# A change to a kernel

A Trainium2 kernel in raw Bass. Each change is traced through the code before it is run; then its result is given, and at the end why.

## The inputs

From the reference program:

~~~python
kernel_name = 'mk_xattn_ffn_d1_seqx_r4_b34ea5'
~~~

The reference program's inputs, by name, type and shape:

~~~text
x: float32 [8, 256, 256]
ctx_1024: float32 [8, 77, 256]
L0_xattn_ln_gamma: float32 [256]
L0_xattn_ln_beta: float32 [256]
L0_xattn_w_q: float32 [256, 1024]
L0_xattn_w_kv: float32 [256, 2048]
L0_xattn_w_out: float32 [1024, 256]
L0_xattn_b_out: float32 [256]
L0_xattn_gate: float32 [1]
L0_ffn_w_gate: int32 [768, 256]
L0_ffn_w_up: int32 [768, 256]
L0_ffn_w_down: int32 [256, 768]
~~~

## The kernel

This version passes the check below. Parts that the changes do not touch are left out, as marked.

~~~python
from contextlib import ExitStack
import concourse.bass as bass
from concourse import mybir
F32 = mybir.dt.float32
F32R = mybir.dt.float32r
I32 = mybir.dt.int32
ACT = mybir.ActivationFunctionType
ALU = mybir.AluOpType
AXIS_X = mybir.AxisListType.X
P = 128
BANK = 512
HEADS = 16
EPS = 1e-5
RSQRT_SEED = 0x5F3759DF
HOISTED = 2
MISC_BANKS = (6, 7, 3)
SCORE_BANKS = (0, 1, 2)
LAST_BANKS = (1, 2, 4, 5, 0, 7)
LAST_X1T_BANKS = (0, 6)
LAST_DOWN_BANKS = (3, 6)
PE_ORDER = "T0 S2 T1 X1T S3 V0 XT G0 G1 G2 T2 G3 S0 T3 G4 G5 V1 S1 O0 O1 D0 D1".split()
DVE_ORDER = "LN1 M2 LN Z2 X1 M3 O0 H0 Z3 H1 H2 M0 H3 H4 O1 Z0 H5 M1 R0 Z1 R1 AG Y0 Y1".split()
ACT_ORDER = "Ta C0 C1 E2 X1 O0 X WO t0 t1 E3 t2 h0 C2 Tb t3 h1 C3 h2 t4 E0 h3 O1 h4 t5 h5 E1".split()
POOL_ORDER = "P2 Ta X h0 P3 B WO h1 h2 h3 h4 Tb P0 h5 P1 XS2".split()
SP_ORDER = "RES V LN WD OUT".split()
PE_END = "O0.7 O1.7 xa D0.7 ga0 ga1 ga2 ga3 ga4 ga5 xb D1.7 gb0 gb1 gb2 gb3 gb4 gb5 da db".split()
ACT_END = "xa ta0 ta1 ha0 ta2 ha1 ta3 ha2 ta4 ha3 ta5 xb ha4 tb0 ha5 tb1 hb0 tb2 hb1 tb3 hb2 tb4 hb3 tb5 hb4 hb5".split()
DVE_END = ("R0.7 na0 na1 na2 na3 na4 na5 na6 na7 na8 na9 na10 na11 la R1.7 xa nb0 nb1 nb2 Y0.7 nb3 nb4 Ha0 nb5 nb6 Ha1 nb7 nb8 Ha2 "
           "nb9 nb10 nb11 lb Ha3 Ha4 xb Ha5 Hb0 Y1.7 Hb1 Hb2 Hb3 Hb4 Hb5 ya yb").split()
POOL_END = "ha0 ha1 ha2 ha3 ha4 ha5 hb0 hb1 hb2 hb3 hb4 hb5".split()
PE_START = "v0 XT v1 v2 v3 S0 v4 FL S1 v5 v6 v7 v8 v9".split()
ACT_START = "Ta X v0 v1 v2 v3 Tb v4 E0 v5 TG E1 v6 v7 v8 v9".split()
DVE_START = "LN B0 B1 B2 BC M0 BR s4 M1 Z0 Z1 s5 s6 s7 BI".split()
POOL_START = "XS F0 F1 F2 Ta X Tb P0 P1".split()
ACT_TS = "1 3 5 6 8 10 12 13 15".split()
STATS_AFTER = "k2 w0 w1 k3 k4 w2 t2 t3".split()
V_BANKS = (4, 5, None, 2, 3, 4, 5, 4, 3, None)
FIRST_X = 4
CTX_FIRST = 3
WARM_UP = (8, 2)
EXACT = 4096.0
QUANT = 1.0 / 127.0
def xattn_ffn_kernel(nc, x, ctx_in, ln_gamma, ln_beta, w_q, w_kv, w_out, b_out, gate,
                     w_gate, w_up, w_down, out):
    B, S, D = x.shape
    K = ctx_in.shape[1]
    INNER = w_q.shape[1]
    DH = INNER // HEADS
    HID = w_gate.shape[0]
    DC = D // P
    NT = S // P
    IC = INNER // P
    FC = HID // P
    HK = HEADS * K
    HG = HEADS // 2
    HB = HG // 2
    CR = B * K
    RC = (CR + P - 1) // P
    HALF = B // 2
    HC = HALF * K
    SCALE = DH ** -0.5
    NU = 2 * NT
    GK = HG * K
    BK = HB * K
    Q = NT * P
    WP = 4
    WK_AT = (0, 1, 2, 4, 6, IC)
    VS = 4
    LN_STEPS = 2 + 9
    X_STEPS = 4 + 12
    assert HB * K <= BANK and DC == 2 and NT == 2 and 2 * DH == P and RC == VS + 1 and K <= P
    x_dram = x.rearrange("b (t p) d -> p b t d", p=P)
    out_dram = out.rearrange("b (t p) d -> p b t d", p=P)
    ctx_rows = ctx_in.rearrange("b k d -> (b k) d")
    v_scratch = nc.dram_tensor("v_scratch", (CR, INNER), F32, kind="Internal").ap()
    whole, weights_in, parts_in, before_loop = ExitStack(), ExitStack(), ExitStack(), ExitStack()
    with whole:
        def sem(name):
            return whole.enter_context(nc.semaphore(name))
        def sb(name, shape, dt=F32, where=whole):
            return where.enter_context(nc.sbuf_tensor(name, shape, dt))
        wo_hi = sb("wo_hi", [P, IC, D], F32R)
        wo_lo = sb("wo_lo", [P, IC, D], F32R)
        wv_hi = wo_hi[:].rearrange("p i d -> p (i d)").rearrange("p (c n) -> p c n", c=DC)
        wv_lo = wo_lo[:].rearrange("p i d -> p (i d)").rearrange("p (c n) -> p c n", c=DC)
        ident = sb("ident", [P, P])
        gamma = sb("gamma", [P, DC])
        beta = sb("beta", [P, DC])
        tgate = sb("tgate", [P, 1])
        bias = sb("bias", [P, D])
        consts = sb("consts", [P, 3, B * NT])
        mean1 = sb("mean1", [P, B * NT])
        rstd1 = sb("rstd1", [P, B * NT])
        largest = sb("largest", [P, 3])
        largest_row = sb("largest_row", [P, 1])
        largest_of_all = sb("largest_of_all", [1, 1])
        inexact = sb("inexact", [1, 1], I32)
        x_ln = sb("x_ln", [P, NT, D])
        x_hat = sb("x_hat", [P, NT, D])
        with weights_in:
            wv_raw = sb("wv_raw", [P, DC, INNER], where=weights_in)
            with ExitStack() as until_t:
                wqt_hi = sb("wqt_hi", [P, IC, D], F32R, where=until_t)
            wo_raw = sb("wo_raw", [P, IC, D], where=weights_in)
            stats1 = sb("stats1", [P, 2, 6], where=weights_in)
            mv1 = sb("mv1", [P, B * NT, 2], where=weights_in)
            var1 = sb("var1", [P, B * NT], where=weights_in)
            half1 = sb("half1", [P, B * NT], where=weights_in)
            tmp1 = sb("tmp1", [P, B * NT], where=weights_in)
        wg = sb("wg", [P, DC, HID], F32R)
        wu = sb("wu", [P, DC, HID], F32R)
        wd = sb("wd", [P, FC, D], F32R)
        with parts_in:
            ctx_raw = sb("ctx_raw", [P, RC, D], where=parts_in)
            wk_raw = sb("wk_raw", [P, DC, INNER], where=parts_in)
            wk_hi = sb("wk_hi", [P, DC, INNER], F32R, where=parts_in)
            wk_lo = sb("wk_lo", [P, DC, INNER], F32R, where=parts_in)
            wq_raw = sb("wq_raw", [P, DC, INNER], where=parts_in)
        t_all = sb("t_all", [P, DC, B, HK])
        with before_loop:
            wqt_lo = sb("wqt_lo", [P, IC, D], F32R, where=before_loop)
            kt_hi = sb("kt_hi", [P, IC, CR], F32R, where=before_loop)
            kt_lo = sb("kt_lo", [P, IC, CR], F32R, where=before_loop)
            sb("gap", [P, 160 + 2 * IC * D], where=before_loop)
            wg_raw = sb("wg_raw", [P, FC, D], where=before_loop)
            wu_raw = sb("wu_raw", [P, FC, D], where=before_loop)
            wd_raw = sb("wd_raw", [P, DC, HID], where=before_loop)
            ct_hi = sb("ct_hi", [P, DC, CR], F32R, where=before_loop)
            ct_lo = sb("ct_lo", [P, DC, CR], F32R, where=before_loop)
        t_hi = sb("t_hi", [P, DC, HK], F32R)
        t_lo = sb("t_lo", [P, DC, HK], F32R)
        xn = sb("xn", [P, DC, Q])
        xn_hi = sb("xn_hi", [P, DC, Q], F32R)
        xn_lo = sb("xn_lo", [P, DC, Q], F32R)
        probs = sb("probs", [P, NU, GK])
        top = sb("top", [P, NU, HG])
        total = sb("total", [P, NU, HG])
        v = sb("v", [K, INNER])
        with ExitStack() as after_t:
            v_out = sb("v_out", [P, VS, INNER], where=after_t)
            x_rooms = sb("x_rooms", [P, 4 * NT, D], where=after_t)
        pt = sb("pt", [K, HG, Q])
        o_hi = sb("o_hi", [P, IC, Q], F32R)
        o_lo = sb("o_lo", [P, IC, Q], F32R)
        with ExitStack() as raw_read:
            wu_t = sb("wu_t", [P, DC, HID], where=raw_read)
            wd_t = sb("wd_t", [P, FC, D], where=raw_read)
        h_hi = sb("h_hi", [P, FC, Q], F32R)
        h_lo = sb("h_lo", [P, FC, Q], F32R)
        x1_hat = sb("x1_hat", [P, NT, D])
        x2_hi = sb("x2_hi", [P, DC, Q], F32R)
        x2_lo = sb("x2_lo", [P, DC, Q], F32R)
        with ExitStack() as v_made:
            sb("slot", [P, NT, D], where=v_made)
            wg_t = sb("wg_t", [P, DC, HID], where=v_made)
        stream = sb("stream", [P, 2, NT, D])
        tanh_g = sb("tanh_g", [P, 2, Q])
        hid = sb("hid", [P, 2, Q])
        stats = sb("stats", [P, NT, 6])
        mv = sb("mv", [P, NT, 2])
        var_eps = sb("var_eps", [P, NT])
        rstd = sb("rstd", [P, NT])
        tmp = sb("tmp", [P, NT])
        spare = sb("spare", [P, 1])
        ps = whole.enter_context(nc.psum_tensor("ps", [P, 8, BANK], F32))
        ps_p = ps[:, 4:6, :]
        s_in = {n: sem(f"in_{n}") for n in "wq wv wo wg wu wd small".split()}
        s_ctx = [sem("in_ctx_first"), sem("in_ctx_rest")]
# ... lines 169 to 184 left out
        xln_in, xres_in, v_in, y_out = sem("xln_in"), sem("xres_in"), sem("v_in"), sem("y_out")
        scores_done, pt_done, pv_done = sem("scores_done"), sem("pt_done"), sem("pv_done")
        xt_done, x2t_done, gu_done = sem("xt_done"), sem("x2t_done"), sem("gu_done")
        down_done, proj_done = sem("down_done"), sem("proj_done")
        max_done, sub_done, sum_done, rec_done = sem("max_done"), sem("sub_done"), sem("sum_done"), sem("rec_done")
        olo_done, x2lo_done, gated, hid_done = sem("olo_done"), sem("x2lo_done"), sem("gated"), sem("hid_done")
        x1_done, stat_done, ln_step, x1hat_done = sem("x1_done"), sem("stat_done"), sem("ln_step"), sem("x1hat_done")
        aggr_done, spare_cleared = sem("aggr_done"), sem("spare_cleared")
        consts_set = sem("consts_set")
        xhat_done, y_done = sem("xhat_done"), sem("y_done")
        exp_done, pt_copied, ohi_done = sem("exp_done"), sem("pt_copied"), sem("ohi_done")
        thi_done, tanh_done, hhi_done = sem("thi_done"), sem("tanh_done"), sem("hhi_done")
        x2hi_done, xn_done, xnhi_done = sem("x2hi_done"), sem("xn_done"), sem("xnhi_done")
# ... lines 198 to 201 left out
        def last_user(b, name):
# ... lines 203 to 219 left out
            return None
        def wait(eng, s, value):
            if isinstance(value, int) and value <= 0:
                return
            eng.wait_ge(s, value)
# ... lines 225 to 253 left out
        def job_of(token):
            if token[0] == "v":
                return first_v + int(token[1:])
# ... lines 257 to 264 left out
        holder, before = {}, []
# ... lines 266 to 268 left out
        def evacuated(eng, n):
            if n in by_act:
                eng.wait_ge(s_act, by_act[n])
            if n in by_dve:
                eng.wait_ge(s_dve, by_dve[n])
        def residual_of(b, ago=0):
            return stream[:, (b + ago) % 2]
        def x_room(b):
            return x_ln[:] if b == 0 else x_rooms[:, (b - 1) % 4 * NT:((b - 1) % 4 + 1) * NT, :]
        def score_bank(b, u, r):
            return SCORE_BANKS[(2 * NU * b + 2 * u + r) % len(SCORE_BANKS)]
        def last(b):
            return isinstance(b, int) and b == B
        def hid_of(b, f):
            return t_all[:, 0, f, 0:Q] if last(b) else hid[:, f % 2, :]
        def tanh_of(b, f):
            return t_all[:, 1, f, 0:Q] if last(b) else tanh_g[:, f % 2, :]
        def gate_up_psum(b, f):
            return ps[:, LAST_BANKS[f], :] if last(b) else ps[:, bank[f"G{f}"], :]
        def tile(t):
            return slice(t * P, (t + 1) * P)
        def count_in_tile(t, f):
            return FC * (B - 1) + FC * t + f + 1
        def down_psum(b, t):
            return ps[:, LAST_DOWN_BANKS[t] if last(b) else bank[f"D{t}"], 0:D]
        def x1t_psum(t):
            return ps[:, LAST_X1T_BANKS[t], 0:DC * P].rearrange("p (c q) -> p c q", c=DC)
        def rows(r):
            return min(P, CR - r * P)
        def psum_of(n):
            j, b = jobs[n], banks_of(n)[0]
            if j[0] == "ctx":
                return ps[:, b, 0:DC * P].rearrange("p (c r) -> p c r", c=DC)[:, :, 0:rows(j[1])]
            if j[0] == "v":
                return ps[0:rows(j[1]), b, :]
            if j[0] == "k":
                return ps[:, b:b + 2, 0:HC]
            if j[0] == "t":
                return ps[:, b:b + 2, 0:HC].rearrange("p e (b k) -> p e b k", k=K)
            return ps[:, b, :].rearrange("p (c r) -> p c r", c=2)
        def v_slot(r):
            return r if r < VS else VS - 2
        def target(n):
            j = jobs[n]
            if j[0] == "v":
                return v_out[0:rows(j[1]), v_slot(j[1]), j[2] * BANK:(j[2] + 1) * BANK]
            if j[0] == "wg":
                return wg_t[:, :, j[1] * 2 * P:(j[1] + 1) * 2 * P]
            if j[0] == "wu":
                return wu_t[:, :, j[1] * 2 * P:(j[1] + 1) * 2 * P]
            if j[0] == "wd":
                return wd_t[:, 2 * j[1]:2 * j[1] + 2, :]
            return t_all[:, j[3], j[2] * HALF:(j[2] + 1) * HALF,
                         2 * j[1] * K:2 * (j[1] + 1) * K].rearrange("p b (e k) -> p e b k", e=2)
        def parts(n):
            j = jobs[n]
            if j[0] == "ctx":
                cols = slice(j[1] * P, j[1] * P + rows(j[1]))
                return [(psum_of(n), ct_hi[:, :, cols], ct_lo[:, :, cols])]
            if j[0] == "k":
                return [(psum_of(n), kt_hi[:, j[1], :].rearrange("p (n c) -> p n c", n=2),
                         kt_lo[:, j[1], :].rearrange("p (n c) -> p n c", n=2))]
            pairs = slice(2 * j[1], 2 * j[1] + 2)
            return [(psum_of(n), wqt_hi[:, pairs, :], wqt_lo[:, pairs, :])]
        def rsqrt(step, r, v, half, tmp):
            tt = nc.gpsimd.tensor_tensor
            n = v.shape[1]
            step(tt(half, v, consts[:, 1, 0:n], ALU.mult))
            step(nc.gpsimd.tensor_scalar(r.bitcast(I32), v.bitcast(I32), -0.5, RSQRT_SEED, ALU.mult, ALU.add))
            for _ in range(3):
                step(tt(tmp, r, r, ALU.mult))
                step(tt(tmp, tmp, half, ALU.mult))
                step(tt(tmp, tmp, consts[:, 2, 0:n], ALU.add))
                step(tt(r, tmp, r, ALU.mult))
        def start(order, stages):
            for name in order:
                part, fn, *args = stages.get(name, (None, None))
                if part == "start":
                    fn(*args)
                elif part == "next":
                    fn(0, *args)
                else:
                    stages["job"](job_of(name))
        def finish(order, stages):
            for token in order:
                name, _, b = token.partition(".")
                part, fn, *args = stages[name]
                if b:
                    fn(int(b), *args)
                else:
                    fn(*args)
# ... lines 360 to 374 left out
        def first_round(order, stages):
            body(order, stages, 0, ffn=False)
        def other_rounds(order, stages, later=()):
            for b in range(1, B - 1):
                body(order, stages, b)
            body(order, stages, B - 1, nxt=False, later=later)
        block = whole.enter_context(nc.Block())
        @block.sync
        def _(sp):
            def weights_in_place(i):
                if i == 1:
                    sp.wait_ge(s_wol, 1)
                if i == 2:
                    sp.wait_ge(s_ln, 2 * X_STEPS)
                for f in range(FC // 2):
                    evacuated(sp, first_f + i * FC // 2 + f)
                sp.dma_start((wg, wu, wd)[i][:].bitcast(F32), (wg_t, wu_t, wd_t)[i][:]).then_inc(s_wf[i], 16)
            def load_res(b):
                if isinstance(b, int) and b == 0:
                    sp.wait_ge(s_job, last_v + 1)
                if isinstance(b, int) and b == 1:
                    sp.wait_ge(s_wf[0], 16)
                if not (isinstance(b, int) and b < 2):
                    sp.wait_ge(y_out, 16 * (b - 1))
                sp.dma_start(residual_of(b), x_dram[:, b]).then_inc(xres_in, 16)
            def load_ln(n):
                if n < B:
                    sp.wait_ge(xhat_done, NT * n)
                    sp.dma_start(x_ln[:], x_dram[:, n]).then_inc(xln_in, 16)
            def store(b):
                if last(b):
                    for t in range(NT):
                        sp.wait_ge(y_done, NT * (b - 1) + t + 1)
                        sp.dma_start(out_dram[:, b - 1, t], residual_of(b, 1)[:, t]).then_inc(y_out, 16)
                    return
                sp.wait_ge(y_done, NT * b)
                sp.dma_start(out_dram[:, b - 1], residual_of(b, 1)).then_inc(y_out, 16)
            def load_v(n):
                if isinstance(n, int) and n == 1:
                    weights_in_place(0)
                    weights_in_place(1)
                    for s in s_vrow:
                        sp.wait_ge(s, 16)
                wait(sp, pv_done, NU * n)
                sp.dma_start(v[:], v_scratch.rearrange("(b k) n -> b k n", k=K)[n]).then_inc(v_in, 16)
            w_kv_rows = w_kv.rearrange("(c p) n -> p c n", p=P)
# ... lines 421 to 429 left out
            def load_room(b):
                sp.dma_start(x_room(b), x_dram[:, b]).then_inc(s_xs[(b - 1) % 4], 16)
# ... lines 432 to 465 left out
        def _(pe):
            mm = nc.tensor.matmul
            def job(n):
# ... lines 469 to 495 left out
                if kind == "wq":
                    if j[1] == 0:
                        pe.wait_ge(s_in["wq"], 16)
                    for a in range(2):
                        i = 2 * j[1] + a
                        for c in range(DC):
                            ins = nc.tensor.transpose(o[:, a, c * P:(c + 1) * P],
                                                      wq_raw[:, c, i * P:(i + 1) * P], ident[:])
                if kind == "t":
                    i, half, c = j[1:]
                    if half == 0 and c == 0:
                        evacuated(pe, jobs.index(("k", i)))
                        evacuated(pe, jobs.index(("wq", i // 2)))
                    cols = slice(half * HC, (half + 1) * HC)
                    ws = slice(c * P, (c + 1) * P)
                    terms = ((wqt_hi, kt_hi), (wqt_lo, kt_hi), (wqt_hi, kt_lo))
                    for at, (w, k) in enumerate(terms):
                        for e in range(2):
                            ds = slice(e * DH, (e + 1) * DH)
                            ins = mm(ps[:, banks_of(n)[e], 0:HC], w[ds, i, ws], k[ds, i, cols],
                                     start=at == 0, stop=at == len(terms) - 1)
                if kind == "v":
                    if n == first_v:
                        pe.wait_ge(s_wvl, 1)
                    cols = slice(j[2] * BANK, (j[2] + 1) * BANK)
                    rs = slice(j[1] * P, j[1] * P + rows(j[1]))
                    for c in range(DC):
                        mm(o, ct_hi[:, c, rs], wv_hi[:, c, cols], start=c == 0, stop=False)
                        mm(o, ct_hi[:, c, rs], wv_lo[:, c, cols], start=False, stop=False)
                        ins = mm(o, ct_lo[:, c, rs], wv_hi[:, c, cols], start=False, stop=c == DC - 1)
                if kind in ("wg", "wu", "wd"):
# ... lines 527 to 531 left out
                    for a in range(2):
                        for c in range(2):
                            if kind == "wd":
                                f = 2 * j[1] + a
                                ins = nc.tensor.transpose(o[:, a, c * P:(c + 1) * P],
                                                          wd_raw[:, c, f * P:(f + 1) * P], ident[:])
                            else:
                                raw = wg_raw if kind == "wg" else wu_raw
                                ins = nc.tensor.transpose(o[:, c, a * P:(a + 1) * P],
                                                          raw[:, 2 * j[1] + a, c * P:(c + 1) * P], ident[:])
                ins.then_inc(s_job, 1)
            def warm_up(at, times):
                for _ in range(times):
                    mm(ps[:, at, 0:P], ident[:], ident[:], start=True, stop=True)
            def transpose_largest():
                pe.wait_ge(s_row, 1)
                pe.wait_ge(xn_done, DC)
                nc.tensor.transpose(ps[0:1, bank["XT"], 0:P], largest_row[:], ident[:]).then_inc(s_rows, 1)
            pe.wait_ge(s_ident, 1)
            warm_up(7, WARM_UP[0])
# ... lines 552 to 555 left out
            def claim(b, name):
                if isinstance(b, int) and b < 0:
                    return
                user = last_user(b, name)
                if user:
                    pe.wait_ge(*user)
            def scores(b, u):
                g, t = divmod(u, NT)
                if u == 0:
                    pe.wait_ge(xnhi_done, b + 1)
                if t == 0:
                    pe.wait_ge(thi_done, 2 * b + g + 1)
                if isinstance(b, int) and b == 0 and u == 1:
                    evacuated(pe, first_v + V_BANKS.index(SCORE_BANKS[2]))
                qs = slice(t * P, (t + 1) * P)
                for r in range(2):
                    o = ps[:, score_bank(b, u, r), 0:BK]
                    wait(pe, sub_done, 2 * NU * b + 2 * u + r + 1 - len(SCORE_BANKS))
                    cols = slice((g * HG + r * HB) * K, (g * HG + (r + 1) * HB) * K)
                    for c in range(DC):
                        mm(o, xn_hi[:, c, qs], t_hi[:, c, cols], start=c == 0, stop=False)
                    if t == 0 and r == 0:
                        pe.wait_ge(tlo_done, 2 * b + g + 1)
                    for c in range(DC):
                        mm(o, xn_hi[:, c, qs], t_lo[:, c, cols], start=False, stop=False)
                    if u == 0 and r == 0:
                        pe.wait_ge(xnlo_done, b + 1)
                    for c in range(DC):
                        ins = mm(o, xn_lo[:, c, qs], t_hi[:, c, cols], start=False, stop=c == DC - 1)
                    ins.then_inc(scores_done, 1)
            def transpose_probs(b, g, t):
                u = NT * g + t
                pe.wait_ge(probs_done, NU * b + u + 1)
                if isinstance(b, int) and b == 0 and u == 0:
                    for at in (4, 5):
                        evacuated(pe, last_v - V_BANKS[::-1].index(at))
                for q in range(2):
                    m = 2 * t + q
                    if m < 2:
                        wait(pe, olo_done, NU * b + 2 * g + m - 1)
                    else:
                        pe.wait_ge(pt_copied, 8 * b + 4 * g + m - 1)
                    for h in range(HB):
                        hh = q * HB + h
                        ins = nc.tensor.transpose(ps_p[0:K, m % 2, h * P:(h + 1) * P],
                                                  probs[:, u, hh * K:(hh + 1) * K], ident[:])
                    ins.then_inc(pt_done, 1)
            def values(b, g):
                pe.wait_ge(pt_copied, 8 * b + 4 * g + 4)
                if g == 0:
                    pe.wait_ge(v_in, 16 * (b + 1))
                for i in range(2):
                    for pair in range(2):
                        for e in range(2):
                            h = 4 * i + 2 * pair + e
                            gh = g * HG + h
                            ins = mm(ps_p[e * DH:(e + 1) * DH, i, pair * Q:(pair + 1) * Q],
                                     v[:, gh * DH:(gh + 1) * DH], pt[:, h, :], start=True, stop=True)
                    ins.then_inc(pv_done, 1)
            def transpose_x(n):
                pe.wait_ge(xhat_done, NT * (n + 1))
                if isinstance(n, int) and n == 0:
                    evacuated(pe, last_t)
                if isinstance(n, int) and n == 1:
                    pe.wait_ge(s_flag, 1)
                claim(n - 1, "XT")
                for c in range(DC):
                    for t in range(NT):
                        ins = nc.tensor.transpose(ps[:, bank["XT"], c * Q + t * P:c * Q + (t + 1) * P],
                                                  x_hat[:, t, c * P:(c + 1) * P], ident[:])
                ins.then_inc(xt_done, 1)
            def transpose_x1(b):
                pe.wait_ge(x1hat_done, NT * b)
                for c in range(DC):
                    for t in range(NT):
                        ins = nc.tensor.transpose(ps[:, bank["X1T"], c * Q + t * P:c * Q + (t + 1) * P],
                                                  x1_hat[:, t, c * P:(c + 1) * P], ident[:])
                ins.then_inc(x2t_done, 1)
            def transpose_x1_tile(t):
                pe.wait_ge(x1hat_done, NT * (B - 1) + t + 1)
                if t == 1:
                    pe.wait_ge(x1_done, NT * B)
                for c in range(DC):
                    ins = nc.tensor.transpose(x1t_psum(t)[:, c, :], x1_hat[:, t, c * P:(c + 1) * P], ident[:])
                ins.then_inc(x2t_done, 1)
            def whole(ap, general):
                return ap.bitcast(F32) if general else ap
            def gate_up(b, f, general):
# ... lines 644 to 647 left out
                claim(b, f"G{f}")
                fs = slice(f * P, (f + 1) * P)
                o = gate_up_psum(b, f)
                for w, at in ((wg, 0), (wu, Q)):
# ... lines 652 to 658 left out
            def gate_up_tile(t, f, general):
# ... lines 660 to 663 left out
                elif LAST_BANKS[f] == bank["D0"]:
                    pe.wait_ge(y_done, NT * (B - 2) + 1)
                fs = slice(f * P, (f + 1) * P)
                o = gate_up_psum(B, f)
                for w, at in ((wg, t * P), (wu, Q + t * P)):
# ... lines 669 to 675 left out
            def down_tile(t, general):
                if t == 0:
                    pe.wait_ge(y_done, NT * (B - 1))
                o = ps[:, LAST_DOWN_BANKS[t], 0:D]
                for f in range(FC):
                    pe.wait_ge(hhi_done, count_in_tile(t, f))
                    mm(o, whole(h_hi[:, f, tile(t)], general), whole(wd[:, f, :], general), start=f == 0, stop=False)
                    pe.wait_ge(hlo_done, count_in_tile(t, f))
                    ins = mm(o, whole(h_lo[:, f, tile(t)], general), whole(wd[:, f, :], general), start=False, stop=f == FC - 1)
                ins.then_inc(down_done, 1)
# ... lines 686 to 699 left out
            def project(b, t):
# ... lines 701 to 703 left out
                o = ps[:, bank[f"O{t}"], 0:D]
                ts = slice(t * P, (t + 1) * P)
                for i in range(IC):
                    if t == 0 and i % 2 == 0:
                        pe.wait_ge(ohi_done, NU * b + i // 2 + 1)
                    mm(o, o_hi[:, i, ts], wo_hi[:, i, :], start=i == 0, stop=False)
                    mm(o, o_hi[:, i, ts], wo_lo[:, i, :], start=False, stop=False)
                    if t == 0 and i % 2 == 0:
                        pe.wait_ge(olo_done, NU * b + i // 2 + 1)
                    ins = mm(o, o_lo[:, i, ts], wo_hi[:, i, :], start=False, stop=i == IC - 1)
                ins.then_inc(proj_done, 1)
            def stages_of(general):
                stages = {"X1T": ("ffn", transpose_x1), "XT": ("next", transpose_x)}
                for u in range(NU):
                    stages[f"S{u}"] = ("next" if u < HOISTED else "now", scores, u)
                    stages[f"T{u}"] = ("now", transpose_probs, u // NT, u % NT)
# ... lines 720 to 735 left out
            inexact_here = pe.value_load(inexact[0:1, 0:1])
            with pe.If(inexact_here > 0):
                first_round(PE_ORDER, stages_of(True))
                other_rounds(PE_ORDER, stages_of(True), PE_END)
                finish(PE_END, stages_of(True))
            with pe.Else():
                first_round(PE_ORDER, stages_of(False))
                other_rounds(PE_ORDER, stages_of(False), PE_END)
                finish(PE_END, stages_of(False))
        @block.scalar
        def _(act):
            def copy(n):
                act.wait_ge(s_job, n + 1)
                if n < first_t:
                    for part in parts(n):
                        ins = nc.scalar.copy(part[1], part[0])
                    ins.then_inc(s_act, 1)
                else:
                    if jobs[n][0] == "v" and jobs[n][1] == VS:
                        act.wait_ge(s_vrow[v_slot(VS)], 16)
                    nc.scalar.copy(target(n), psum_of(n)).then_inc(s_act, 1)
            def wk_part(i):
                cols = slice(WK_AT[i] * P, WK_AT[i + 1] * P)
                act.wait_ge(s_wk[WK_AT[i] * WP // IC], 16)
                nc.scalar.copy(wk_hi[:, :, cols], wk_raw[:, :, cols]).then_inc(s_wkh, 1)
            def wout_hi():
                act.wait_ge(s_in["wo"], 16)
                act.wait_ge(s_job, last_v + 1)
                nc.scalar.copy(wo_hi[:], wo_raw[:]).then_inc(s_woh, 1)
            for n in act_jobs:
                if n < first_v:
                    copy(n)
                if jobs[n] == ("ctx", 0):
                    wk_part(0)
                if jobs[n] == ("ctx", CTX_FIRST - 1):
                    wk_part(1)
                if jobs[n][0] == "k" and jobs[n][1] < 3:
                    wk_part(jobs[n][1] + 2)
            def tanh_of_gate():
                act.wait_ge(s_in["small"], 64)
                nc.scalar.activation(tgate[:], tgate[:], ACT.Tanh).then_inc(s_tgate, 1)
            def exponentials(b, u):
                act.wait_ge(sub_done, 2 * (NU * b + u + 1))
                nc.scalar.activation(probs[:, u, :], probs[:, u, :], ACT.Exp, scale=SCALE).then_inc(exp_done, 1)
            def copy_pt(b, g, t):
                for q in range(2):
                    m = 4 * g + 2 * t + q
                    act.wait_ge(pt_done, 8 * b + m + 1)
                    if t == 0 and q == 0:
                        wait(act, pv_done, NU * b + 2 * g)
                        if isinstance(b, int) and b == 0 and g == 0:
                            for row in range(RC):
                                if v_slot(row) < 2:
                                    act.wait_ge(s_vrow[row], 16)
                    nc.scalar.copy(pt[:, q * HB:(q + 1) * HB, t * P:(t + 1) * P],
                                   ps_p[0:K, m % 2, :].rearrange("k (h q) -> k h q", h=HB)).then_inc(pt_copied, 1)
            def copy_o(b, g):
                for i in range(2):
                    n = 2 * g + i
                    act.wait_ge(pv_done, NU * b + n + 1)
                    if n == 0:
                        wait(act, proj_done, NT * b)
                        if isinstance(b, int) and b == 0:
                            for row in range(RC):
                                if v_slot(row) >= 2:
                                    act.wait_ge(s_vrow[row], 16)
                    nc.scalar.copy(o_hi[:, 2 * n:2 * n + 2, :],
                                   ps_p[:, i, :].rearrange("p (i q) -> p i q", i=2)).then_inc(ohi_done, 1)
            def split_t(n, g):
                if isinstance(n, int) and n == 0:
                    act.wait_ge(s_job, last_t + 1)
                    act.wait_ge(s_dve, max(by_dve[m] for m in by_dve if m <= last_t))
                    act.wait_ge(s_act, max(by_act[m] for m in by_act if m <= last_t))
                if not (isinstance(n, int) and n == 0):
                    act.wait_ge(scores_done, 2 * (NU * (n - 1) + NT * (g + 1)))
                    act.wait_ge(tlo_done, 2 * (n - 1) + g + 1)
                nc.scalar.copy(t_hi[:, :, g * GK:(g + 1) * GK],
                               t_all[:, :, n, g * GK:(g + 1) * GK]).then_inc(thi_done, 1)
            def affine_x(n):
                act.wait_ge(xt_done, n + 1)
                if isinstance(n, int) and n == 0:
                    act.wait_ge(s_in["small"], 64)
                if not (isinstance(n, int) and n == 0):
                    act.wait_ge(xnhi_done, n)
                    act.wait_ge(xnlo_done, n)
                for c in range(DC):
                    nc.scalar.activation(xn[:, c, :], ps[:, bank["XT"], c * Q:(c + 1) * Q], ACT.Identity,
                                         scale=gamma[:, c:c + 1], bias=beta[:, c:c + 1]).then_inc(xn_done, 1)
                act.wait_ge(xn_done, DC * (n + 1))
                if not (isinstance(n, int) and n == 0):
                    act.wait_ge(scores_done, 2 * NU * n)
                nc.scalar.copy(xn_hi[:], xn[:]).then_inc(xnhi_done, 1)
            def split_x2(b):
                act.wait_ge(x2t_done, b)
                nc.scalar.copy(x2_hi[:], ps[:, bank["X1T"], :].rearrange("p (c q) -> p c q", c=DC)).then_inc(x2hi_done, 1)
            def split_x2_tile(t):
                act.wait_ge(x2t_done, B + t)
                nc.scalar.copy(x2_hi[:, :, tile(t)], x1t_psum(t)).then_inc(x2hi_done, 1)
            def tanh_tile(t, f):
                act.wait_ge(gu_done, count_in_tile(t, f))
                nc.scalar.activation(tanh_of(B, f)[:, tile(t)], gate_up_psum(B, f)[:, tile(t)], ACT.Tanh,
                                     scale=QUANT / 2).then_inc(tanh_done, 1)
            def split_h_tile(t, f):
                act.wait_ge(hid_done, count_in_tile(t, f))
                nc.scalar.copy(h_hi[:, f, tile(t)], hid_of(B, f)[:, tile(t)]).then_inc(hhi_done, 1)
            def tanh(b, f):
                act.wait_ge(gu_done, FC * (b - 1) + f + 1)
                if f >= 2:
                    act.wait_ge(gated, FC * (b - 1) + f - 1)
                nc.scalar.activation(tanh_of(b, f), gate_up_psum(b, f)[:, 0:Q], ACT.Tanh,
                                     scale=QUANT / 2).then_inc(tanh_done, 1)
            def split_h(b, f):
                if b == 1 and f == 0:
                    act.wait_ge(s_wf[2], 16)
                act.wait_ge(hid_done, FC * (b - 1) + f + 1)
                nc.scalar.copy(h_hi[:, f, :], hid_of(b, f)).then_inc(hhi_done, 1)
            stages = {"X1": ("ffn", split_x2), "X": ("next", affine_x),
                      "Ta": ("next", split_t, 0), "Tb": ("next", split_t, 1)}
            for u in range(NU):
                stages[f"E{u}"] = ("next" if u < HOISTED else "now", exponentials, u)
                stages[f"C{u}"] = ("now", copy_pt, u // NT, u % NT)
# ... lines 857 to 861 left out
            for t in range(NT):
                stages["x" + "ab"[t]] = ("start", split_x2_tile, t)
                for f in range(FC):
                    stages["t" + "ab"[t] + str(f)] = ("start", tanh_tile, t, f)
                    stages["h" + "ab"[t] + str(f)] = ("start", split_h_tile, t, f)
            stages["job"], stages["WO"], stages["TG"] = copy, ("first", wout_hi), ("start", tanh_of_gate)
            start(ACT_START, stages)
            first_round(ACT_ORDER, stages)
# ... lines 870 to 872 left out
        def _(pool):
            nc.gpsimd.memset(ident[:], 0.0).then_inc(s_ident0, 1)
            pool.wait_ge(s_ident0, 1)
            nc.gpsimd.affine_select(out=ident[:], in_=ident[:], compare_op=ALU.not_equal, fill=1.0,
                                    base=0, pattern=[[-1, P]], channel_multiplier=1).then_inc(s_ident, 1)
            for i, value in enumerate((EPS, -0.5, 1.5)):
# ... lines 879 to 889 left out
            def step(ins):
                steps[0] += 1
                ins.then_inc(s_ln, 1)
                if steps[0] % X_STEPS > 0:
                    pool.wait_ge(s_ln, steps[0])
            def x_scales(first, end):
                pool.wait_ge(consts_set, 3)
                pool.wait_ge(s_aggr, NT * end)
                at = slice(NT * first, NT * end)
                step(nc.gpsimd.tensor_copy(mean1[:, at], mv1[:, at, 0]))
                step(nc.gpsimd.tensor_scalar(var1[:, at], mv1[:, at, 1], 1.0 + EPS, EPS * EPS, ALU.mult, ALU.add))
                rsqrt(step, rstd1[:, at], var1[:, at], half1[:, at], tmp1[:, at])
                assert steps[0] % X_STEPS == 0
            def to_float(i):
                name, raw = (("wg", wg_raw), ("wu", wu_raw), ("wd", wd_raw))[i]
                pool.wait_ge(s_in[name], 16)
                nc.gpsimd.tensor_copy(raw[:], raw[:].bitcast(I32)).then_inc(s_float[i], 1)
            def wout_lo():
                pool.wait_ge(s_woh, 1)
                nc.gpsimd.tensor_tensor(wo_lo[:], wo_raw[:], wo_hi[:].bitcast(F32), ALU.subtract).then_inc(s_wol, 1)
            def normalise(b, u):
                pool.wait_ge(rec_done, NU * b + u + 1)
                p = probs[:, u, :].rearrange("p (h k) -> p h k", k=K)
                nc.gpsimd.tensor_tensor(p, p, total[:, u, :].unsqueeze(2).to_broadcast([P, HG, K]),
                                        ALU.mult).then_inc(probs_done, 1)
            def split_t(n, g):
                pool.wait_ge(thi_done, 2 * n + g + 1)
                cols = slice(g * GK, (g + 1) * GK)
                nc.gpsimd.tensor_tensor(t_lo[:, :, cols], t_all[:, :, n, cols], t_hi[:, :, cols].bitcast(F32),
                                        ALU.subtract).then_inc(tlo_done, 1)
            def split_xn(n):
                pool.wait_ge(xnhi_done, n + 1)
                nc.gpsimd.tensor_tensor(xn_lo[:], xn[:], xn_hi[:].bitcast(F32), ALU.subtract).then_inc(xnlo_done, 1)
            def split_h(b, f):
                if b == 1 and f == 0:
                    pool.wait_ge(s_wf[2], 16)
                pool.wait_ge(hhi_done, FC * (b - 1) + f + 1)
                nc.gpsimd.tensor_tensor(h_lo[:, f, :], hid_of(b, f), h_hi[:, f, :].bitcast(F32),
                                        ALU.subtract).then_inc(hlo_done, 1)
            def split_h_tile(t, f):
                pool.wait_ge(hhi_done, count_in_tile(t, f))
                nc.gpsimd.tensor_tensor(h_lo[:, f, tile(t)], hid_of(B, f)[:, tile(t)], h_hi[:, f, tile(t)].bitcast(F32),
                                        ALU.subtract).then_inc(hlo_done, 1)
            def bias_x(b):
                if isinstance(b, int) and b == 0:
                    pool.wait_ge(s_bias, 1)
                pool.wait_ge(xres_in, 16 * (b + 1))
                nc.gpsimd.tensor_tensor(residual_of(b), residual_of(b), bias[:].unsqueeze(1).to_broadcast([P, NT, D]),
                                        ALU.add).then_inc(xres_biased, 1)
# ... lines 939 to 955 left out
        def _(dve):
            def copy(n):
                dve.wait_ge(s_job, n + 1)
                if n < first_t:
                    dve.wait_ge(s_act, by_act[n])
                    for psum, hi, lo in parts(n):
                        ins = nc.vector.tensor_tensor(lo, psum, hi.bitcast(F32), ALU.subtract)
                    ins.then_inc(s_dve, 1)
                else:
                    nc.vector.tensor_copy(target(n), psum_of(n)).then_inc(s_dve, 1)
            def stat(i):
                b, t = i // NT, i % NT
                if b == 0:
                    dve.wait_ge(xln_in, 16)
                else:
                    dve.wait_ge(s_xs[(b - 1) % 4], 16 * ((b - 1) // 4 + 1))
                if i >= 2:
                    dve.wait_ge(s_aggr, i - 1)
                nc.vector.bn_stats(stats1[:, i % 2, :], x_room(b)[:, t, :]).then_inc(s_stat, 1)
                dve.wait_ge(s_stat, i + 1)
                nc.vector.bn_aggr(mv1[:, i, :], stats1[:, i % 2, :]).then_inc(s_aggr, 1)
            def stats_of(b):
                for t in range(NT):
                    stat(NT * b + t)
            def gated_bias():
                dve.wait_ge(s_tgate, 1)
                nc.vector.tensor_scalar(bias[:], bias[:], tgate[:, 0:1], None, ALU.mult).then_inc(s_bias, 1)
            def largest_weight(i):
                dve.wait_ge(s_float[i], 1)
                raw = (wg_raw, wu_raw, wd_raw)[i]
                nc.vector.tensor_reduce(largest[:, i:i + 1], raw[:].rearrange("p a b -> p (a b)"), AXIS_X, ALU.max,
                                        apply_absolute_value=True).then_inc(s_large[i], 1)
            def largest_of_partition():
                for s in s_large:
                    dve.wait_ge(s, 1)
                nc.vector.reduce_max(largest_row[:], largest[:], AXIS_X).then_inc(s_row, 1)
            def exactness():
                dve.wait_ge(s_rows, 1)
                nc.vector.reduce_max(largest_of_all[:], ps[0:1, bank["XT"], 0:P], AXIS_X).then_inc(s_flag, 1)
                dve.wait_ge(s_flag, 1)
                nc.vector.tensor_scalar(inexact[:], largest_of_all[:], EXACT, None, ALU.is_gt).then_inc(s_flag, 1)
# ... lines 997 to 1002 left out
            def maxima(b, u):
# ... lines 1004 to 1006 left out
                for r in range(2):
                    dve.wait_ge(scores_done, half + r + 1)
                    if b > 0:
                        dve.wait_ge(sub_done, half + r + 1 - 2 * NU)
                    nc.vector.reduce_max(top[:, u, heads[r]], psum[r], AXIS_X).then_inc(max_done, 1)
                if b > 0:
                    dve.wait_ge(pt_done, 8 * (b - 1) + 2 * (u + 1))
                for r in range(2):
                    dve.wait_ge(max_done, half + r + 1)
                    nc.vector.tensor_tensor(
                        probs[:, u, r * BK:(r + 1) * BK].rearrange("p (h k) -> p h k", k=K), psum[r],
                        top[:, u, heads[r]].unsqueeze(2).to_broadcast([P, HB, K]),
                        ALU.subtract).then_inc(sub_done, 1)
            def sums(b, u):
                dve.wait_ge(exp_done, NU * b + u + 1)
                if not (isinstance(b, int) and b == 0):
                    dve.wait_ge(probs_done, NU * (b - 1) + u + 1)
                nc.vector.reduce_sum(total[:, u, :], probs[:, u, :].rearrange("p (h k) -> p h k", k=K),
                                     AXIS_X).then_inc(sum_done, 1)
                dve.wait_ge(sum_done, NU * b + u + 1)
                nc.vector.reciprocal(total[:, u, :], total[:, u, :]).then_inc(rec_done, 1)
            def split_o(b, g):
                for i in range(2):
                    n = 2 * g + i
                    dve.wait_ge(ohi_done, NU * b + n + 1)
                    if n == 0:
                        wait(dve, proj_done, NT * b)
                    nc.vector.tensor_tensor(o_lo[:, 2 * n:2 * n + 2, :],
                                            ps_p[:, i, :].rearrange("p (i q) -> p i q", i=2),
                                            o_hi[:, 2 * n:2 * n + 2, :].bitcast(F32), ALU.subtract).then_inc(olo_done, 1)
            def split_x2(b):
                dve.wait_ge(x2hi_done, b)
                nc.vector.tensor_tensor(x2_lo[:], ps[:, bank["X1T"], :].rearrange("p (c q) -> p c q", c=DC),
                                        x2_hi[:].bitcast(F32), ALU.subtract).then_inc(x2lo_done, 1)
            def hidden(b, f):
                n = FC * (b - 1) + f
                dve.wait_ge(tanh_done, n + 1)
                if f >= 2:
                    dve.wait_ge(hlo_done, n - 1)
                nc.vector.scalar_tensor_tensor(hid_of(b, f), tanh_of(b, f), 1.0,
                                               gate_up_psum(b, f)[:, 0:Q], ALU.add, ALU.mult).then_inc(gated, 1)
                dve.wait_ge(gated, n + 1)
                nc.vector.tensor_tensor(hid_of(b, f), hid_of(b, f), gate_up_psum(b, f)[:, Q:2 * Q],
                                        ALU.mult).then_inc(hid_done, 1)
            def normalise_x(n):
                if n in (0, FIRST_X):
                    dve.wait_ge(s_ln, X_STEPS if n == 0 else 2 * X_STEPS)
                dve.wait_ge(xln_in, 16 * (n + 1))
                if not (isinstance(n, int) and n == 0):
                    dve.wait_ge(xt_done, n)
                for t in range(NT):
                    col = NT * n + t
                    at = slice(col, col + 1) if isinstance(n, int) else bass.ds(col, 1)
                    nc.vector.tensor_scalar(x_hat[:, t, :], x_ln[:, t, :], mean1[:, at], rstd1[:, at],
                                            ALU.subtract, ALU.mult).then_inc(xhat_done, 1)
            def result(b, t):
                dve.wait_ge(down_done, NT * (b - 1) + t + 1)
                x1 = residual_of(b, 1)[:, t, :]
                nc.vector.scalar_tensor_tensor(x1, down_psum(b, t), 0.5 * QUANT ** 3, x1, ALU.mult, ALU.add).then_inc(y_done, 1)
            def residual(b, t):
                dve.wait_ge(proj_done, NT * b + t + 1)
                if t == 0:
                    dve.wait_ge(xres_biased, b + 1)
                x1 = residual_of(b)[:, t, :]
                nc.vector.scalar_tensor_tensor(x1, ps[:, bank[f"O{t}"], 0:D], tgate[:, 0:1], x1,
                                               ALU.mult, ALU.add).then_inc(x1_done, 1)
                dve.wait_ge(x1_done, NT * b + t + 1)
                nc.vector.bn_stats(stats[:, t, :], x1).then_inc(stat_done, 1)
            def aggregate(b):
                if b == B - 1:
                    return
                dve.wait_ge(stat_done, NT * (b + 1))
                nc.vector.memset(spare[:], 0.0).then_inc(spare_cleared, 1)
                for t in range(NT):
                    nc.vector.bn_aggr(mv[:, t, :], stats[:, t, :]).then_inc(aggr_done, 1)
                norm_scale(b)
# ... lines 1083 to 1085 left out
                def step(ins):
                    done[0] += 1
                    ins.then_inc(ln_step, 1)
                    if done[0] < LN_STEPS * (b + 1):
                        dve.wait_ge(ln_step, done[0])
# ... lines 1091 to 1098 left out
            def normalise_x1(b):
                dve.wait_ge(ln_step, LN_STEPS * (b + 1))
                for t in range(NT):
                    nc.vector.tensor_scalar(x1_hat[:, t, :], residual_of(b)[:, t, :], mv[:, t, 0:1], rstd[:, t:t + 1],
                                            ALU.subtract, ALU.mult).then_inc(x1hat_done, 1)
# ... lines 1104 to 1126 left out
            def normalise_x1_tile(t):
                dve.wait_ge(ln_step, LN_STEPS * (B + t))
                nc.vector.tensor_scalar(x1_hat[:, t, :], residual_of(B, 1)[:, t, :], mv[:, t, 0:1], rstd[:, t:t + 1],
                                        ALU.subtract, ALU.mult).then_inc(x1hat_done, 1)
            def split_x2_tile(t):
                dve.wait_ge(x2hi_done, B + t)
                nc.vector.tensor_tensor(x2_lo[:, :, tile(t)], x1t_psum(t), x2_hi[:, :, tile(t)].bitcast(F32),
                                        ALU.subtract).then_inc(x2lo_done, 1)
            def hidden_tile(t, f):
                n = count_in_tile(t, f)
                h, psum = hid_of(B, f)[:, tile(t)], gate_up_psum(B, f)
                dve.wait_ge(tanh_done, n)
                nc.vector.scalar_tensor_tensor(h, tanh_of(B, f)[:, tile(t)], 1.0, psum[:, tile(t)], ALU.add,
                                               ALU.mult).then_inc(gated, 1)
                dve.wait_ge(gated, n)
                nc.vector.tensor_tensor(h, h, psum[:, Q + t * P:Q + (t + 1) * P], ALU.mult).then_inc(hid_done, 1)
# ... lines 1143 to 1174 left out
_INS = ["x", "ctx_1024", "L0_xattn_ln_gamma", "L0_xattn_ln_beta", "L0_xattn_w_q", "L0_xattn_w_kv",
        "L0_xattn_w_out", "L0_xattn_b_out", "L0_xattn_gate", "L0_ffn_w_gate", "L0_ffn_w_up", "L0_ffn_w_down"]
def kernel(**inputs):
# ... lines 1178 to 1182 left out
    for name in _INS:
        a = np.ascontiguousarray(inputs[name])
        arrays[f"in_{name}"] = a
        args.append(nc.dram_tensor(f"in_{name}", a.shape, mybir.dt.from_np(a.dtype), kind="ExternalInput").ap())
    shape = arrays["in_x"].shape
    args.append(nc.dram_tensor("out", shape, F32, kind="ExternalOutput").ap())
# ... lines 1189 to 1192 left out
~~~

## The check

Each version is built for the chip and then run in the instruction-level simulator with its race detector on. The run must end, and the outputs must be finite and agree with the reference within bounds. A version can fail by a data race, a semaphore race, a deadlock, NaN or inf, wrong values, a read of memory that it has not written, or a refusal by the build. The simulator fills memory that was never written with NaN and refuses most reads of bytes that still belong to an earlier tile.

## Change 1, to the kernel above

~~~diff
--- before.py
+++ after.py
@@ -83,6 +83,8 @@
         wo_lo = sb("wo_lo", [P, IC, D], F32R)
         wv_hi = wo_hi[:].rearrange("p i d -> p (i d)").rearrange("p (c n) -> p c n", c=DC)
         wv_lo = wo_lo[:].rearrange("p i d -> p (i d)").rearrange("p (c n) -> p c n", c=DC)
+        with ExitStack() as seen_as_f32r:
+            ident_r = sb("ident_r", [P, P], F32R, where=seen_as_f32r)
         ident = sb("ident", [P, P])
         gamma = sb("gamma", [P, DC])
         beta = sb("beta", [P, DC])
@@ -132,6 +134,8 @@
         xn = sb("xn", [P, DC, Q])
         xn_hi = sb("xn_hi", [P, DC, Q], F32R)
         xn_lo = sb("xn_lo", [P, DC, Q], F32R)
+        with ExitStack() as seen_as_f32r:
+            probs_r = sb("probs_r", [P, NU, GK], F32R, where=seen_as_f32r)
         probs = sb("probs", [P, NU, GK])
         top = sb("top", [P, NU, HG])
         total = sb("total", [P, NU, HG])
@@ -597,8 +601,8 @@
                         pe.wait_ge(pt_copied, 8 * b + 4 * g + m - 1)
                     for h in range(HB):
                         hh = q * HB + h
-                        ins = nc.tensor.transpose(ps_p[0:K, m % 2, h * P:(h + 1) * P],
-                                                  probs[:, u, hh * K:(hh + 1) * K], ident[:])
+                        ins = nc.tensor.transpose(ps_p[0:K, m % 2, h * P:(h + 1) * P].bitcast(F32R),
+                                                  probs_r[:, u, hh * K:(hh + 1) * K], ident_r[:])
                     ins.then_inc(pt_done, 1)
             def values(b, g):
                 pe.wait_ge(pt_copied, 8 * b + 4 * g + 4)
~~~

### Trace

1. The hunks in order.
 - Hunk 1 adds `ident_r`, [P, P] F32R, 512 bytes per partition. Its own `ExitStack` closes just before `ident` is allocated.
 - Hunk 2 adds `probs_r`, [P, NU, GK] F32R, in the same way, just before `probs`.
 - Hunk 3 makes `transpose_probs` read `probs_r` and `ident_r`, and bitcasts the output in banks 4 and 5 to F32R. No semaphore, wait or count changes.

2. Does the new allocation move anything or cost space? `with ExitStack() as seen_as_f32r:` ends after one line, so its bytes are released. `ident` is next, with equal shape and 4-byte elements: [P,P] is 128·4 = 512 bytes in both. `probs_r` and `probs` both hold NU·GK·4 bytes. The kernel already uses closed stacks this way: `until_t` closes after `wqt_hi` and `wo_raw` follows. Net growth is zero, and each pair shares a start address.

3. Who writes the bytes that `ident_r` names? Pool writes `nc.gpsimd.memset(ident[:], 0.0)`, then `affine_select(out=ident[:], ...)` with `.then_inc(s_ident, 1)`. PE runs `pe.wait_ge(s_ident, 1)` before its first work. The time order is closed for the bytes. All the printed writes go through `ident`; no printed line writes `ident_r`.

4. Who writes the bytes of `probs_r`? DVE `maxima` writes `probs[:, u, ...]`, ACT overwrites with Exp, and Pool multiplies with `.then_inc(probs_done, 1)`. For b=0, u=0 PE waits `probs_done` ≥ 1; for b=1, u=2 it waits NU+3 = 7; for the last b, u=3, it waits 4B. NU is 4. The completion order is therefore unchanged. Again every printed writer names `probs`, an F32 tensor, and none names `probs_r`.

5. Could the next round overwrite `probs` while PE reads it under the other name? For b > 0 `maxima` waits `pt_done >= 8 * (b - 1) + 2 * (u + 1)`. At b=1, u=0 that is 2, the two increments of transposes q=0 and q=1 for u=0. At u=3 it is 8, all of round 0. PE increments on the last transpose of each q, and the Trainium skill's TensorE page states that matmuls complete in program order. No race appears.

6. Are the operands legal by shape and type? Input, identity and output are all F32R. The PSUM page says that a transpose writes the input dtype uncast, and the output bitcast keeps this equality. At h=3 the output columns are 384 to 511, inside a bank. The slice `hh * K:(hh + 1) * K` ends at 8K = GK for hh=7, inside `probs_r`. Element size is 4 bytes, so starts stay aligned. Banks 4 and 5 are still guarded by `olo_done` and `pt_copied`.

7. Does F32R cost accuracy? Elsewhere `nc.scalar.copy(xn_hi[:], xn[:])` followed by a subtraction makes a hi and a lo part, so F32R evidently holds fewer bits than F32 when written by an engine. Here nothing rounds `probs` before the read. If the transpose moves words unchanged, the result is exact; if it rounds, the probabilities carry a small relative error. The Trainium skill does not say which for F32R, so a fault in the values is only possible.

8. Does the read under a released name satisfy the check's memory rule? Allocation order is `probs_r`, released, then `probs` over the same bytes. The first `transpose_probs(0, 0, 0)` reads `probs_r[:, 0, 0:K]`. Those bytes were last written for `probs`; `probs_r` was never filled. In the same instruction `ident_r` has the same condition against `ident`. The stated check can fail a read of memory that was never written, and it refuses most reads of bytes that still belong to an earlier tile. By address the bytes are finite and ordered; by tensor they belong to somebody else. In the passing text, the printed shared view of this kind, `wv_hi`, is built from `wo_hi[:]` itself, so its reads keep the owning name.

9. Weighing: order, bounds, space and PSUM handover close in steps 2 to 6. The open place is step 8, met at the first probability transpose of round 0 on every schedule. If ownership is kept by byte only, the read passes and the remaining risk is the rounding of step 7 or a dtype refusal by the builder. The forecast is a refused read through `probs_r` or `ident_r`, with moderate confidence.

Verdict before the run: it reads memory that it has not written, or goes out of bounds (chance of passing: 42 in 100).

### Result

The version read memory that it had not written, or went out of bounds.

~~~text
RuntimeError: Attempt to read data for sbuf tensor ident_r (id: 8) accessed memory that's potentially conflicting with
  - ident (line 81, 
~~~

## Trying a fix

Step 8 found this: the read named is of `ident_r` (id 8), the bytes conflict with `ident`, given with line 81 before the message is cut. `probs_r` is read in the same way, under a released name. Both reads are to take the owning tensor's name with F32R only as a view, so both aliases go.

~~~diff
--- before.py
+++ after.py
@@ -84,6 +84,4 @@
         wv_hi = wo_hi[:].rearrange("p i d -> p (i d)").rearrange("p (c n) -> p c n", c=DC)
         wv_lo = wo_lo[:].rearrange("p i d -> p (i d)").rearrange("p (c n) -> p c n", c=DC)
-        with ExitStack() as seen_as_f32r:
-            ident_r = sb("ident_r", [P, P], F32R, where=seen_as_f32r)
         ident = sb("ident", [P, P])
         gamma = sb("gamma", [P, DC])
@@ -135,6 +133,4 @@
         xn_hi = sb("xn_hi", [P, DC, Q], F32R)
         xn_lo = sb("xn_lo", [P, DC, Q], F32R)
-        with ExitStack() as seen_as_f32r:
-            probs_r = sb("probs_r", [P, NU, GK], F32R, where=seen_as_f32r)
         probs = sb("probs", [P, NU, GK])
         top = sb("top", [P, NU, HG])
@@ -603,5 +599,6 @@
                         hh = q * HB + h
                         ins = nc.tensor.transpose(ps_p[0:K, m % 2, h * P:(h + 1) * P].bitcast(F32R),
-                                                  probs_r[:, u, hh * K:(hh + 1) * K], ident_r[:])
+                                                  probs[:, u, hh * K:(hh + 1) * K].bitcast(F32R),
+                                                  ident[:].bitcast(F32R))
                     ins.then_inc(pt_done, 1)
             def values(b, g):
~~~

Input and identity now keep the names `probs` and `ident` under which Pool wrote them, and all three operands of the transpose stay F32R. Addresses, semaphores and counts are as in the passing kernel. Two risks were hidden by the first fault: the build may demand that F32R operands come from a producer that writes F32R, and the transpose may round the probabilities. Neither is settled by the printed code, so passing is likelier than not. Chance of passing: 63 in 100.

The patched version was refused by the build.

~~~text
DOES NOT COMPILE: [INTERNAL_ERROR] [NCC_INLA001] Unhandled exception with message: === BIR verification failed ===
Reason: Instruction output is consumed by FP32r matmult I-731 but is not rounded to FP32r
Instruction: I-6309
Opcode: TensorScalarAffineSelect
Instruction Source: (TensorScalarAffineSelect: I-6309)Source Kernel "kernel:"File "kernel.py",line 877
Output index: 0
Argument AP:
Access Pattern: [[128,128],[1,128]]
Offset: 0
Memory Location: {ident}@SB<0,32896>(128x512)#Internal DebugInfo: <ident||[128, 128]>
[cut]
~~~

### A second try, on top of the first

The first cause held and the refused read is gone; the patch fell short, because the build wants an F32R matmul operand rounded by its producer. The message, cut after its trace, names I-6309, the `affine_select` at line 877 writing `ident` (128x512) as F32 for matmul I-731. Reading `ident[:].bitcast(F32R)` set it off. `probs` has the same slip: DVE, ACT and Pool all write F32. Both operands need to be written in F32R. Bitcasting every writer would round scores before Exp. So the identity is made in `ident_0` and copied as F32R to `ident`, and `normalise` reads `probs` and writes `probs_r`, which the transpose reads. Each pair shares bytes, and each name is now written before it is read, unlike in change 1. No SBUF is added.

~~~diff
--- before.py
+++ after.py
@@ -84,4 +84,6 @@
         wv_hi = wo_hi[:].rearrange("p i d -> p (i d)").rearrange("p (c n) -> p c n", c=DC)
         wv_lo = wo_lo[:].rearrange("p i d -> p (i d)").rearrange("p (c n) -> p c n", c=DC)
+        with ExitStack() as until_ident:
+            ident_0 = sb("ident_0", [P, P], where=until_ident)
         ident = sb("ident", [P, P])
         gamma = sb("gamma", [P, DC])
@@ -133,4 +135,6 @@
         xn_hi = sb("xn_hi", [P, DC, Q], F32R)
         xn_lo = sb("xn_lo", [P, DC, Q], F32R)
+        with ExitStack() as normalised:
+            probs_r = sb("probs_r", [P, NU, GK], F32R, where=normalised)
         probs = sb("probs", [P, NU, GK])
         top = sb("top", [P, NU, HG])
@@ -599,5 +603,5 @@
                         hh = q * HB + h
                         ins = nc.tensor.transpose(ps_p[0:K, m % 2, h * P:(h + 1) * P].bitcast(F32R),
-                                                  probs[:, u, hh * K:(hh + 1) * K].bitcast(F32R),
+                                                  probs_r[:, u, hh * K:(hh + 1) * K],
                                                   ident[:].bitcast(F32R))
                     ins.then_inc(pt_done, 1)
@@ -873,8 +877,10 @@
         @block.gpsimd
         def _(pool):
-            nc.gpsimd.memset(ident[:], 0.0).then_inc(s_ident0, 1)
+            nc.gpsimd.memset(ident_0[:], 0.0).then_inc(s_ident0, 1)
             pool.wait_ge(s_ident0, 1)
-            nc.gpsimd.affine_select(out=ident[:], in_=ident[:], compare_op=ALU.not_equal, fill=1.0,
-                                    base=0, pattern=[[-1, P]], channel_multiplier=1).then_inc(s_ident, 1)
+            nc.gpsimd.affine_select(out=ident_0[:], in_=ident_0[:], compare_op=ALU.not_equal, fill=1.0,
+                                    base=0, pattern=[[-1, P]], channel_multiplier=1).then_inc(s_ident0, 1)
+            pool.wait_ge(s_ident0, 2)
+            nc.gpsimd.tensor_copy(ident[:].bitcast(F32R), ident_0[:]).then_inc(s_ident, 1)
             for i, value in enumerate((EPS, -0.5, 1.5)):
                 nc.gpsimd.memset(consts[:, i, :], value).then_inc(consts_set, 1)
@@ -912,5 +918,6 @@
                 pool.wait_ge(rec_done, NU * b + u + 1)
                 p = probs[:, u, :].rearrange("p (h k) -> p h k", k=K)
-                nc.gpsimd.tensor_tensor(p, p, total[:, u, :].unsqueeze(2).to_broadcast([P, HG, K]),
+                p_r = probs_r[:, u, :].rearrange("p (h k) -> p h k", k=K)
+                nc.gpsimd.tensor_tensor(p_r, p, total[:, u, :].unsqueeze(2).to_broadcast([P, HG, K]),
                                         ALU.mult).then_inc(probs_done, 1)
             def split_t(n, g):
~~~

Both operands now have one F32R producer, and `s_ident` still follows the finished identity after one more Pool wait, at count 2. Each `normalise` rewrites the slice the transpose reads, and the next `maxima` rewrites it under `probs` only after `pt_done`. Risks: the simulator may not let ownership pass back and forth between `probs` and `probs_r`; rounded probabilities may leave the bounds; likely no left-out line counts `s_ident0`. Passing is somewhat likelier than not. Chance of passing: 60 in 100.

The patched version passed the check.

The run confirms, in the simulator and not on a chip, both written aliases and F32R producers together; no run tested a hunk alone. The patch cures both faults and keeps the F32R transpose, but gives up the unrounded probabilities. The first try's "with F32R only as a view, so both aliases go" is false as a need: the transpose passes reading `probs_r`. That no left-out line counts `s_ident0` was a guess, marked likely.

## Why change 1 failed

The stated check refuses most reads of bytes that still belong to an earlier tile, and the runs show that a write under the name read makes them its own: `probs` and `probs_r` take turns on one address. In the kernel before the change, each transpose in `transpose_probs` read `ident` and `probs` under the names that were written.

The second rule, as the build's message puts it for the `affine_select`: an engine output that an F32R matmul consumes must be rounded to F32R. Before the change these transposes were F32, so the rule did not reach them; change 1 got through the build, where no printed line wrote the released names.

On a chip the bytes would be there and ordered: PE waits `s_ident` and `probs_done`. This refusal concerns only the checker. What an F32R transpose does to values not rounded beforehand is not run.

The trace in hindsight. The forecast was right, by the right cause, and step 8 decided it. Step 9 left open whether ownership goes by byte alone; the message settles that against a read through a name that was not written, and the patched version shows that a released name may be read once it has been written. Step 8 takes `probs_r` to be refused as well, which no run shows.

Of the types, step 6 asks only that those of the operands agree. It leaves out the producer, on which the build refused the first try; step 7 saw that nothing rounds `probs`, but drew from it a question of accuracy, and step 9 named a dtype refusal as a remaining risk. Recounted and holding: 128·4 = 512 bytes, 7 = NU+3 with NU = 4, `pt_done` 2 and 8, columns 384 to 511. The patched version stays within the bounds with rounded probabilities; step 7's question about unrounded ones stays open. Steps 3 and 4 speak of printed writers only; `maxima` is partly left out.

To carry over. When a change gives the same SBUF bytes a second tensor name by releasing one allocation before the next, check that each read that the check does not exempt uses the name under which the bytes were last written; for most reads, ordered, initialised bytes alone do not satisfy this checker. When it turns a matmul or transpose to F32R, check also that the engine instruction that produces each operand writes it as F32R.
